# A change to a kernel

A Trainium2 kernel in raw Bass for eight cores. Each change is traced through the code before it is run; then its result is given, and at the end why.

## The inputs

From the reference program:

~~~python
kernel_name = 'mk_sandwich_d1_jaxref_1024_737a38'
~~~

The reference program's inputs, by name, type and shape, before any split over the cores:

~~~text
L0_attn_x: float32 [8, 4096, 1024]
L0_attn_ln1_g: float32 [1024]
L0_attn_ln1_b: float32 [1024]
L0_attn_ln2_g: float32 [1024]
L0_attn_ln2_b: float32 [1024]
L0_attn_Wq: float32 [1024, 1024]
L0_attn_bq: float32 [1024]
L0_attn_Wk: float32 [1024, 1024]
L0_attn_bk: float32 [1024]
L0_attn_Wv: float32 [1024, 1024]
L0_attn_bv: float32 [1024]
L0_attn_Wi: float32 [1024, 1]
L0_attn_bi: float32 [1]
L0_attn_Wf: float32 [1024, 1]
L0_attn_bf: float32 [1]
L0_attn_Wo: float32 [1024, 1024]
L0_attn_bo: float32 [1024]
L0_attn_W1: float32 [1024, 3072]
L0_attn_b1: float32 [3072]
L0_attn_W2: float32 [3072, 1024]
L0_attn_b2: float32 [1024]
L0_ffn_fc1_A: float32 [256, 1024, 64]
L0_ffn_fc1_B: float32 [256, 64, 4096]
L0_ffn_fc2_A: float32 [256, 4096, 64]
L0_ffn_fc2_B: float32 [256, 64, 1024]
L0_ffn_fc1_logits: float32 [256]
L0_ffn_fc2_logits: float32 [256]
~~~

## The kernel

This version passes the check below. Parts that the changes do not touch are left out, as marked.

~~~python
import numpy as np
import ml_dtypes
from contextlib import ExitStack
import concourse.bass as bass
import concourse.mybir as mybir
from concourse.bass_utils import run_bass_kernel_spmd
F32 = mybir.dt.float32
BF16 = mybir.dt.bfloat16
U32 = mybir.dt.uint32
AF = mybir.ActivationFunctionType
ALU = mybir.AluOpType
AX = mybir.AxisListType
f32 = np.float32
S, D, NT = 4096, 1024, 32
HA = 3072
FF = 4096
NEXP, RK, TOPK = 256, 64, 32
EPS = 1e-5
NG = 8
FILL0, PER = 3, 5
SET_LOG, SET_EXP, SET_GELU = "natural_log_exp_and_others", "exp_and_others", "gelu_apprx_tanh_and_others"
class Count:
    def __init__(self, sem):
        self.sem = sem
        self.n = 0
    def up(self):
        self.n += 1
        return self.sem, 1
    def now(self):
        return self.sem, self.n
def build_program():
    nc = bass.Bass("TRN2", target_bir_lowering=False)
    st = ExitStack()
    def din(name, shape, dt=F32):
        return nc.dram_tensor(name, shape, dt, kind="ExternalInput").ap()
    def dint(name, shape, dt=F32):
        return nc.dram_tensor(name, shape, dt).ap()
    def sb(name, shape, dt=F32):
        return st.enter_context(nc.sbuf_tensor(name, shape, dt))[:, :]
    def ps(name, cols, dt=F32):
        return st.enter_context(nc.psum_tensor(name, [128, cols], dt))[:, :]
    def sem(name):
        return st.enter_context(nc.semaphore(name))
    def sems(name, n):
        return [sem(f"{name}_{p}") for p in range(n)]
    x_d = din("x", [S, D])
    wv_d = din("wv", [D, D])
    wo_d = din("wo", [D, D])
    wfi_d = din("wfi", [128, 16])
    w1a_d = din("w1a", [D, HA])
    w2a_d = din("w2a", [HA, D])
    bv_d = din("bv", [1, D])
    bo_d = din("bo", [1, D])
# ... lines 54 to 69 left out
    out_d = nc.dram_tensor("out", [S, D], F32, kind="ExternalOutput").ap()
# ... lines 71 to 78 left out
    H = sb("H", [128, 16384], BF16)
    HT = sb("HT", [128, 4096], BF16)
    HH = sb("HH", [128, 4096], BF16)
    X = sb("X", [128, 8192], BF16)
    Y = sb("Y", [128, 4096], BF16)
# ... lines 84 to 111 left out
    ylt = sb("ylt", [128, 1])
    powc = sb("powc", [128, 1])
    C = ps("C", 1024)
    VO = ps("VO", 1024)
    N = ps("N", 1024)
    M = ps("M", 512)
    T = ps("T", 1024, BF16)
    def fv(region, o, cols):
        return region[:, o:o + 2 * cols].bitcast(F32)
    blk = [W1[:, b * 8192:(b + 1) * 8192] for b in range(3)]
    resw = [W2[:, h * 8192:(h + 1) * 8192] for h in range(2)]
    stg = [fv(W2, 16384 + s * 1024, 512) for s in range(8)] + [fv(W1, 16384 + s * 1024, 512) for s in range(8)]
    tk = fv(H, 0, 2048)
    z = [fv(H, p * 2048, 1024) for p in range(2)]
    bvb, bob = fv(H, 4096, 1024), fv(H, 6144, 1024)
    rst = fv(H, 8192, 1024)
    wst = [H[:, 10240 + s * 512:10752 + s * 512] for s in range(4)]
    xr = [fv(H, 12288 + p * 2048, 1024) for p in range(2)]
    vt = [Y[:, p * 1024:(p + 1) * 1024] for p in range(2)]
    rbf = Y[0:1, 2048:3072]
    Lm = [fv(Y, 3072 + p * 256, 128) for p in range(2)]
    Eb = Y[:, 3584:3712]
    sc = [Y[:, 3712 + p * 128:3840 + p * 128] for p in range(2)]
    brow = Y[0:1, 3968:4096]
    xs = [fv(X, s * 2048, 1024) for s in range(4)]
    hh = [HH[:, i * 1024:(i + 1) * 1024] for i in range(4)]
    hT = [HT[:, c * 512:(c + 1) * 512] for c in range(8)]
    mh = [H[:, j * 512:(j + 1) * 512] for j in range(24)]
    pr = [fv(H, 12288 + s * 1024, 512) for s in range(2)]
    b2b = fv(H, 14336, 1024)
    xbr = [fv(E2, p * 2048, 1024) for p in range(2)]
    xrr = [fv(E2, 4096 + p * 2048, 1024) for p in range(2)]
    y = [fv(Y, p * 2048, 1024) for p in range(2)]
    gh = [H[:, j * 512:(j + 1) * 512] for j in range(32)]
    xn3 = xs[0:2]
    x1r = xs[2:4]
    BK = [C[:, 0:512], C[:, 512:1024], M[:, :]]
    YP = [VO, N]
    def wv_b(c):
        return E1[:, c * 1024:(c + 1) * 1024]
    def wo_b(c):
        return E2[:, c * 1024:(c + 1) * 1024]
    def w1a_piece(n):
        o = (8192, 12288, 16384, 20480, 0, 4096)[n]
        return W1[:, o:o + 4096]
    def w1a(j, c):
        return w1a_piece(j // 4)[:, c * 512 + (j % 4) * 128:c * 512 + (j % 4 + 1) * 128]
    def w2a_piece(q):
        o = (16384, 0, 8192)[q]
        return W2[:, o:o + 8192]
    def w2a(fb, n):
        return w2a_piece(fb // 8)[:, (fb % 8) * 1024 + n * 512:(fb % 8) * 1024 + (n + 1) * 512]
    def w1c_piece(n):
        return W1[:, n * 4096:(n + 1) * 4096] if n < 6 else E1[:, (n - 6) * 4096:(n - 5) * 4096]
    def w1c(j, c):
        return w1c_piece(j // 4)[:, c * 512 + (j % 4) * 128:c * 512 + (j % 4 + 1) * 128]
    def w2c_piece(q):
        return W2[:, q * 8192:(q + 1) * 8192] if q < 3 else E2
    def w2c(fb, n):
        return w2c_piece(fb // 8)[:, (fb % 8) * 1024 + n * 512:(fb % 8) * 1024 + (n + 1) * 512]
    def composed(j):
        k, b = j // 8, j % 8
        if k < 8:
            return w1c_d[:, k * 4096 + b * 512:k * 4096 + (b + 1) * 512]
        fb, n = (k - 8) * 4 + b % 4, b // 4
        return w2c_d[:, fb * 1024 + n * 512:fb * 1024 + (n + 1) * 512]
    def fills(t):
        if t < FILL0 or t > 30:
            return [None] * 5
        if t < 19:
            return [(t - FILL0) * 5 + b for b in range(5)]
        return [80 + (t - 19) * 4 + b for b in range(4)] + [None]
    def slot(u):
        if u < 32:
            return u % 16, u // 16 + 1
        return u % 8, 2 + (u - 32) // 8 + 1
    def ln_source(v):
        if v < 32:
            return x_d[v * 128:(v + 1) * 128, :]
        if v < 64:
            return xb_d[(v - 32) * 128:(v - 31) * 128, :]
        return x1_d[(v - 64) * 128:(v - 63) * 128, :]
    def rows(t_d, u):
        return t_d[u * 128:(u + 1) * 128, :]
    s_ct = sem("s_ct")
    s_cc = sem("s_cc")
    s_bb = sem("s_bb")
    s_wv, s_wo, s_wfi = sem("s_wv"), sem("s_wo"), sem("s_wfi")
    s_dve, s_act = sem("s_dve"), sem("s_act")
    s_tkp, s_tkv, s_tka = sem("s_tkp"), sem("s_tkv"), sem("s_tka")
    s_idx = sem("s_idx")
    s_stg, s_blk, s_cst = sems("s_stg", 16), sems("s_blk", 3), sems("s_cst", 4)
    s_scl, s_cmm, s_cev = sem("s_scl"), sem("s_cmm"), sem("s_cev")
    s_x = sems("s_x", 4)
    s_var, s_rs, s_hh = sem("s_var"), sem("s_rs"), sem("s_hh")
    s_tr, s_te = sem("s_tr"), sem("s_te")
    s_fi, s_zg, s_ln, s_lg = sem("s_fi"), sem("s_zg"), sem("s_ln"), sem("s_lg")
    s_L, s_d, s_E, s_dec, s_sc = sem("s_L"), sem("s_d"), sem("s_E"), sem("s_dec"), sem("s_sc")
    s_m, s_den, s_n = sem("s_m"), sem("s_den"), sem("s_n")
    s_xr, s_xs = sems("s_xr", 2), sems("s_xs", 2)
    s_xin, s_xb = sem("s_xin"), sem("s_xb")
    s_v, s_vt, s_o, s_z, s_th = sem("s_v"), sem("s_vt"), sem("s_o"), sem("s_z"), sem("s_th")
    s_st, s_rst, s_rbf = sem("s_st"), sem("s_rst"), sem("s_rbf")
    s_w1a, s_w2a = sems("s_w1a", 6), sems("s_w2a", 3)
    s_b2b = sem("s_b2b")
    s_mm1, s_p, s_lr, s_mh, s_mm2 = sem("s_mm1"), sem("s_p"), sem("s_lr"), sem("s_mh"), sem("s_mm2")
    s_xbr, s_xrr, s_xb2 = sems("s_xbr", 2), sems("s_xrr", 2), sem("s_xb2")
    s_y, s_yv, s_yr, s_x1 = sem("s_y"), sem("s_yv"), sem("s_yr"), sem("s_x1")
    s_x1s = sems("s_x1s", 2)
    s_w1c, s_w2c = sems("s_w1c", 8), sems("s_w2c", 4)
    s_x3, s_v3, s_r3, s_h3 = sems("s_x3", 2), sem("s_v3"), sem("s_r3"), sem("s_h3")
    s_t3, s_e3 = sem("s_t3"), sem("s_e3")
    s_mm3, s_ge, s_mm4 = sem("s_mm3"), sem("s_ge"), sem("s_mm4")
    s_ov, s_or, s_oy, s_out = sem("s_ov"), sem("s_or"), sem("s_oy"), sem("s_out")
    s_x1r, s_os = sems("s_x1r", 2), sems("s_os", 2)
    dv, ac = Count(s_dve), Count(s_act)
    lrb, gt, osc = tk[:, 0:512], tk[:, 512:1536], tk[:, 1536:1664]
    pair, rk, gm, nm = tk[:, 1664:1672], tk[:, 1680:1684], tk[:, 1684:1686], tk[:, 1686:1688]
    em, mk, emm, tot = tk[:, 1688:1692], tk[:, 1692:1696], tk[:, 1696:1700], tk[:, 1700:1704]
    ssum, sinv = tk[:, 1704:1706], tk[:, 1706:1708]
    slots, rsel, idf = tk[0:32, 1712:1716], tk[0:32, 1728:1792], tk[:, 1792:1824]
    lrow, ctk, sel = rst[0:1, 0:512], tk[:, 1828:1867], tk[0:32, 1872:2016]
    lcol, iota32, kvals, r64 = ctk[:, 0:4], ctk[:, 4:36], ctk[:, 36:38], ctk[:, 38:39]
    hsel, qsel = sel[:, 0:128], sel[:, 128:144]
    with nc.Block() as block:
        @block.sync
        def _(e):
            def load_x(v):
                if v >= 4:
                    e.wait_ge(s_hh, v - 3)
                if 32 <= v < 64:
                    u = v - 32
                    e.wait_ge(s_xs[u % 2], 16 * (u // 2 + 1))
                if v >= 64:
                    u = v - 64
                    e.wait_ge(s_x1s[u % 2], 16 * (u // 2 + 1))
                e.dma_start(xs[v % 4], ln_source(v)).then_inc(s_x[v % 4], 16)
            def load_xr(t):
                if t >= 2:
                    e.wait_ge(s_xs[t % 2], 16 * (t // 2))
                e.dma_start(xr[t % 2], rows(x_d, t)).then_inc(s_xr[t % 2], 16)
            def store_composed(j):
                if j is not None:
                    e.wait_ge(s_cev, j + 1)
                    e.dma_start(composed(j), wst[j % 4]).then_inc(s_cst[j % 4], 16)
            def load_res(u):
                p = u % 2
                if u >= 2:
                    e.wait_ge(s_x1, u - 1)
                e.dma_start(xbr[p], rows(xb_d, u)).then_inc(s_xbr[p], 16)
                e.dma_start(xrr[p], rows(x_d, u)).then_inc(s_xrr[p], 16)
            for out, in_ in ((lrow, lrow_d), (c_ones, onesq_d), (ctk, ctk_d), (sel, sel_d)):
                e.dma_start(out, in_).then_inc(s_ct, 16)
            for v in range(4):
                load_x(v)
            e.dma_start(bfi, bfi_d.partition_broadcast(128)).then_inc(s_cc, 16)
            for out, in_ in ((c_idb, idb_d), (gb, gb_d), (c_tri, tri_d), (c_mstr, mstr_d),
                             (c_onesb, onesb_d), (b1c, b1c_d)):
                e.dma_start(out, in_).then_inc(s_cc, 16)
            e.dma_start(bvb, bv_d.partition_broadcast(128)).then_inc(s_bb, 16)
            e.dma_start(bob, bo_d.partition_broadcast(128)).then_inc(s_bb, 16)
            load_xr(0)
            load_xr(1)
            for v in range(4, 8):
                load_x(v)
            for t in range(NT):
                fl = fills(t)
                q, G = t % 4, t // 4
                store_composed(fl[0])
                e.wait_ge(s_xb, t + 1)
                e.dma_start(rows(xb_d, t), xr[t % 2]).then_inc(s_xs[t % 2], 16)
                for f in fl[1:5]:
                    store_composed(f)
                if t == 1:
                    for i in range(4):
                        load_x(8 + i)
                elif t > 1 and q < 2 and G + 2 <= 9:
                    for i in range(2):
                        load_x(4 * (G + 2) + 2 * q + i)
                if t + 2 < NT:
                    load_xr(t + 2)
            for p in range(2):
                e.wait_ge(s_xs[p], 16 * (NT // 2))
            e.dma_start(b2b, b2a_d.partition_broadcast(128)).then_inc(s_b2b, 16)
            e.wait_ge(s_z, 2 * NT)
            load_res(0)
            load_res(1)
            for p in range(4):
                e.wait_ge(s_cst[p], 16 * 32)
            for n in (6, 7):
                e.dma_start(w1c_piece(n), w1c_d[:, n * 4096:(n + 1) * 4096]).then_inc(s_w1c[n], 16)
            for g in range(NG):
                if g + 2 <= 8:
                    for i in range(4):
                        load_x(32 + 4 * (g + 2) + i)
                if g == 7:
                    e.wait_ge(s_mm1, 24 * NG)
                    for n in range(6):
                        e.dma_start(w1c_piece(n), w1c_d[:, n * 4096:(n + 1) * 4096]).then_inc(s_w1c[n], 16)
                for i in range(4):
                    u = 4 * g + i
                    e.wait_ge(s_x1, u + 1)
                    e.dma_start(rows(x1_d, u), y[u % 2]).then_inc(s_x1s[u % 2], 16)
                    if u + 2 < NT:
                        load_res(u + 2)
            e.wait_ge(s_mm2, NT)
            for q in range(4):
                e.dma_start(w2c_piece(q), w2c_d[:, q * 8192:(q + 1) * 8192]).then_inc(s_w2c[q], 16)
            def load_x3(v):
                if v < 6:
                    e.wait_ge(s_hh, 68)
                else:
                    e.wait_ge(s_h3, v - 5)
                e.dma_start(xn3[v % 2], rows(x1_d, v)).then_inc(s_x3[v % 2], 16)
            def load_x1r(u):
                if u < 2:
                    e.wait_ge(s_hh, 68)
                else:
                    e.wait_ge(s_out, u - 1)
                e.dma_start(x1r[u % 2], rows(x1_d, u)).then_inc(s_x1r[u % 2], 16)
            for p in range(2):
                e.wait_ge(s_x1s[p], 16 * (NT // 2))
            load_x3(4)
            load_x3(5)
            load_x1r(0)
            load_x1r(1)
            for g in range(NG):
                for i in range(4):
                    if 4 * g + 6 + i < NT:
                        load_x3(4 * g + 6 + i)
                for i in range(4):
                    u = 4 * g + i
                    e.wait_ge(s_out, u + 1)
                    e.dma_start(rows(out_d, u), y[u % 2]).then_inc(s_os[u % 2], 16)
                    if u + 2 < NT:
                        load_x1r(u + 2)
            for p in range(2):
                e.wait_ge(s_os[p], 16 * (NT // 2))
        @block.gpsimd
        def _(e):
            def gather_res(w, half, q0=0, q1=16):
                for q in range(q0, q1):
                    u = w * 32 + half * 16 + q
                    p, uses = slot(u)
                    if u >= 32:
                        e.wait_ge(s_scl, max(u - 7, 32))
                    elif u >= 16:
                        e.wait_ge(s_scl, u - 15)
                    e.indirect_dma_start(stg[p], None, a1t_d if w == 0 else b2t_d,
                                         bass.IndirectOffsetOnAxis(idx[:, w * 16 + q:w * 16 + q + 1], 0),
                                         element_offset=half * 512).then_inc(s_stg[p], 16)
            def gather_blk(k):
                w = k // 8
                if k == 2:
                    e.wait_ge(s_scl, 32)
                for q in range(16):
                    if k == 9:
                        if q % 4 == 0:
                            e.wait_ge(s_cmm, 56 + q // 4)
                    elif k >= 2 and q % 2 == 0 and k + q > 2:
                        e.wait_ge(s_cmm, 8 * (k - 2) + q // 2)
                    e.indirect_dma_start(blk[k % 3][:, q * 512:(q + 1) * 512], None, b1t_d if w == 0 else a2t_d,
                                         bass.IndirectOffsetOnAxis(idx[:, w * 16 + q:w * 16 + q + 1], 0),
                                         element_offset=(k % 8) * 512).then_inc(s_blk[k % 3], 16)
            e.memset(powc, -0.5)
            e.wait_ge(s_x[1], 16)
            for c in range(8):
                e.dma_start(wv_b(c), rows(wv_d, c)).then_inc(s_wv, 16)
            e.dma_start(wfi, wfi_d).then_inc(s_wfi, 16)
            for c in range(8):
                e.dma_start(wo_b(c), rows(wo_d, c)).then_inc(s_wo, 16)
            e.wait_ge(s_idx, 1)
            gather_res(0, 0)
            gather_blk(0)
            gather_res(0, 1)
            for k in range(1, 9):
                gather_blk(k)
            gather_res(1, 0, 0, 8)
            gather_blk(9)
            gather_res(1, 0, 8, 16)
            gather_res(1, 1)
            for k in range(10, 12):
                gather_blk(k)
            def load_w1a(n):
                e.dma_start(w1a_piece(n).rearrange("p (c f) -> p c f", c=8),
                            w1a_d.rearrange("(c p) f -> p c f", p=128)[:, :, n * 512:(n + 1) * 512]
                            ).then_inc(s_w1a[n], 16)
            def load_w2a(q):
                e.dma_start(w2a_piece(q).rearrange("p (c f) -> p c f", c=8),
                            w2a_d.rearrange("(c p) f -> p c f", p=128)[:, q * 8:(q + 1) * 8, :]
                            ).then_inc(s_w2a[q], 16)
            e.wait_ge(s_scl, 64)
            load_w2a(0)
            for k in range(12, 16):
                gather_blk(k)
            e.wait_ge(s_cmm, 8 * 14)
            load_w1a(0)
            load_w1a(1)
            e.wait_ge(s_cmm, 8 * 15)
            load_w1a(2)
            load_w1a(3)
            e.wait_ge(s_cmm, 8 * 16)
            load_w1a(4)
            load_w1a(5)
            load_w2a(1)
            load_w2a(2)
            e.wait_ge(s_b2b, 16)
            for u in range(NT):
                p = u % 2
                e.wait_ge(s_xbr[p], 16 * (u // 2 + 1))
                e.tensor_tensor(xbr[p], xbr[p], b2b, op=ALU.add).then_inc(s_xb2, 1)
            def norm3(v):
                e.wait_ge(s_v3, v - 3)
                e.tensor_tensor(rs1[v % 2][:, 0:1], lnt[:, v % 2:v % 2 + 1], powc, op=ALU.pow).then_inc(s_r3, 1)
            for g in range(NG):
                for i in range(4):
                    v = 4 * (g + 1) + i
                    if v < NT:
                        norm3(v)
                for i in range(4):
                    u = 4 * g + i
                    e.wait_ge(s_ov, u + 1)
                    e.tensor_tensor(yrs[u % 2], ylt if u % 2 == 0 else lnt[:, 4:5], powc, op=ALU.pow).then_inc(s_or, 1)
        @block.tensor
        def _(e):
            e.wait_ge(s_ct, 16 * 4)
            e.matmul(C[:, 0:512], c_ones[0:1, :], lrow, start=True, stop=True).then_inc(s_tkp, 1)
            e.wait_ge(s_tkv, 1)
            e.matmul(C[:, 512:516], c_ones, emm, start=True, stop=True).then_inc(s_tkp, 1)
            e.wait_ge(s_tkv, 2)
            for w in range(2):
                for c in range(2):
                    k = 2 * w + c
                    mm = e.matmul(C[0:32, 520 + 2 * w:522 + 2 * w], osc[:, k * 32:(k + 1) * 32],
                                  pair[:, 2 * k:2 * k + 2], start=(c == 0), stop=(c == 1))
            mm.then_inc(s_tkp, 1)
            e.wait_ge(s_tkv, 3)
            e.matmul(C[:, 576:640], hsel, rsel, start=True, stop=True).then_inc(s_tkp, 1)
            def transposes(L, p):
                if p == 0:
                    e.wait_ge(s_hh, 4 * L + 4)
                if L + p > 0:
                    e.wait_ge(s_te, 4 * L + p)
                for c2 in range(2):
                    for i in range(4):
                        tr = e.transpose(T[:, c2 * 512 + i * 128:c2 * 512 + (i + 1) * 128],
                                         hh[i][:, (2 * p + c2) * 128:(2 * p + c2 + 1) * 128], c_idb)
                tr.then_inc(s_tr, 1)
            def gates(G):
                e.wait_ge(s_te, 4 * G + 4)
                if G >= 1:
                    e.wait_ge(s_dec, 4 * G)
                for i in range(4):
                    for c in range(8):
                        mm = e.matmul(M[:, 2 * i:2 * i + 2], hT[c][:, i * 128:(i + 1) * 128],
                                      wfi[:, 2 * c:2 * c + 2], start=(c == 0), stop=(c == 7))
                mm.then_inc(s_fi, 1)
            def value(t):
                e.wait_ge(s_te, 4 * (t // 4) + 4)
                if t == 1:
                    e.wait_ge(s_z, 2)
                if t >= 2:
                    e.wait_ge(s_rst, t - 1)
                for n in range(2):
                    for c in range(8):
                        mm = e.matmul(VO[:, n * 512:(n + 1) * 512], hT[c][:, (t % 4) * 128:(t % 4 + 1) * 128],
                                      wv_b(c)[:, n * 512:(n + 1) * 512], start=(c == 0), stop=(c == 7))
                    mm.then_inc(s_v, 1)
            def ogate(t):
                for n in range(2):
                    e.wait_ge(s_vt, 2 * t + 1 + n)
                    for c in range(8):
                        mm = e.matmul(VO[:, n * 512:(n + 1) * 512], hT[c][:, (t % 4) * 128:(t % 4 + 1) * 128],
                                      wo_b(c)[:, n * 512:(n + 1) * 512], start=(c == 0), stop=(c == 7))
                    mm.then_inc(s_o, 1)
            def decays(t):
                e.wait_ge(s_L, t + 1)
                if t == 0:
                    e.wait_ge(s_zg, 1)
                else:
                    e.wait_ge(s_rst, t)
                e.matmul(M[:, 128:256], Lm[t % 2], c_tri, start=True, stop=True).then_inc(s_d, 1)
            def att_main(t):
                e.wait_ge(s_sc, t + 1)
                e.wait_ge(s_vt, 2 * t + 2)
                e.wait_ge(s_dec, t + 1)
                e.wait_ge(s_zg, min((t + 1) // 4 + 1, 8))
                if t >= 1:
                    e.wait_ge(s_n, t)
                last = t == 0
                e.matmul(N[:, 0:512], sc[t % 2], vt[t % 2][:, 0:512], start=True, stop=last)
                e.matmul(N[:, 512:1024], sc[t % 2], vt[t % 2][:, 512:1024], start=True, stop=last)
                mm = e.matmul(M[:, 8:9], sc[t % 2], c_onesb, start=True, stop=last)
                if t >= 1:
                    e.wait_ge(s_rbf, t)
                    e.matmul(M[:, 8:9], brow, rbd[0:1, :], start=False, stop=True)
                    e.matmul(N[:, 0:512], brow, rbf[:, 0:512], start=False, stop=True)
                    mm = e.matmul(N[:, 512:1024], brow, rbf[:, 512:1024], start=False, stop=True)
                mm.then_inc(s_m, 1)
            def att_state(t):
                e.wait_ge(s_z, 2 * (t + 2))
                e.wait_ge(s_den, t + 1)
                col = sc[t % 2][:, 127:128]
                e.matmul(VO[0:1, 0:512], col, vt[t % 2][:, 0:512], start=True, stop=True)
                e.matmul(VO[0:1, 512:1024], col, vt[t % 2][:, 512:1024], start=True, stop=True)
                e.matmul(M[0:1, 9:10], col, c_onesb, start=True, stop=True).then_inc(s_st, 1)
            def compose(j):
                if j is None:
                    return
                k, b = j // 8, j % 8
                if b == 0:
                    e.wait_ge(s_blk[k % 3], 256 * (k // 3 + 1))
                if b == 0 or b == 4:
                    e.wait_ge(s_scl, 32 * (k // 8) + 16 * (b // 4 + 1))
                if j >= 2:
                    e.wait_ge(s_cev, j - 1)
                for q in range(16):
                    if k < 8:
                        l = resw[b // 4][:, q * 512 + (b % 4) * 128:q * 512 + (b % 4 + 1) * 128]
                        r = blk[k % 3][:, q * 512:(q + 1) * 512]
                    else:
                        l = blk[k % 3][:, q * 512 + (b % 4) * 128:q * 512 + (b % 4 + 1) * 128]
                        r = resw[b // 4][:, q * 512:(q + 1) * 512]
                    mm = e.matmul(C[:, (j % 2) * 512:(j % 2 + 1) * 512], l, r, start=(q == 0), stop=(q == 15))
                mm.then_inc(s_cmm, 1)
            def hidden(g, j):
                jj = 24 * g + j
                if g == 0 and j % 4 == 0:
                    e.wait_ge(s_w1a[j // 4], 16)
                if jj >= 3:
                    e.wait_ge(s_p, jj - 2)
                elif jj == 2:
                    e.wait_ge(s_den, NT)
                else:
                    e.wait_ge(s_cev, 127 + jj)
                for c in range(8):
                    mm = e.matmul(BK[jj % 3], w1a(j, c), hT[c], start=(c == 0), stop=(c == 7))
                mm.then_inc(s_mm1, 1)
            e.wait_ge(s_cc, 16 * 7)
            for p in range(4):
                transposes(0, p)
            e.wait_ge(s_wfi, 16)
            gates(0)
            e.wait_ge(s_wv, 16 * 8)
            value(0)
            decays(0)
            e.wait_ge(s_wo, 16 * 8)
            ogate(0)
            for t in range(NT):
                fl = fills(t)
                q, G = t % 4, t // 4
                if q == 3 and G + 1 < 8:
                    gates(G + 1)
                if t + 1 < NT:
                    value(t + 1)
                compose(fl[0])
                if t == NT - 1:
                    e.wait_ge(s_te, 4 * 8 + 4)
                    hidden(0, 0)
                    hidden(0, 1)
                att_main(t)
                if t + 1 < NT:
                    ogate(t + 1)
                if q == 2:
                    transposes(G + 1, 0)
                compose(fl[1])
                if q == 2:
                    transposes(G + 1, 1)
                compose(fl[2])
                if q == 2:
                    transposes(G + 1, 2)
                if t + 1 < NT:
                    att_state(t)
                compose(fl[3])
                if q == 2:
                    transposes(G + 1, 3)
                if t + 1 < NT:
                    decays(t + 1)
                compose(fl[4])
            for g in range(NG):
                e.wait_ge(s_te, 4 * (8 + g) + 4)
                for j in range(2 if g == 0 else 0, 24):
                    hidden(g, j)
                for i in range(4):
                    u = 4 * g + i
                    if u >= 2:
                        e.wait_ge(s_y, u - 1)
                    elif u == 1:
                        e.wait_ge(s_n, NT)
                    else:
                        e.wait_ge(s_rst, NT - 1)
                    for fb in range(24):
                        if i == 0:
                            e.wait_ge(s_mh, 24 * g + fb + 1)
                        if u == 0 and fb % 8 == 0:
                            e.wait_ge(s_w2a[fb // 8], 16)
                        if fb == 8:
                            transposes(9 + g, i)
                        for n in range(2):
                            mm = e.matmul(YP[u % 2][:, n * 512:(n + 1) * 512], mh[fb][:, i * 128:(i + 1) * 128],
                                          w2a(fb, n), start=(fb == 0), stop=(fb == 23))
                    mm.then_inc(s_mm2, 1)
            def transposes3(L, p):
                if p == 0:
                    e.wait_ge(s_h3, 4 * L)
                if L > 1 or p > 0:
                    e.wait_ge(s_e3, 4 * (L - 1) + p)
                for c2 in range(2):
                    for i in range(4):
                        tr = e.transpose(T[:, c2 * 512 + i * 128:c2 * 512 + (i + 1) * 128],
                                         hh[i][:, (2 * p + c2) * 128:(2 * p + c2 + 1) * 128], c_idb)
                tr.then_inc(s_t3, 1)
            e.wait_ge(s_te, 4 * 16 + 4)
            e.wait_ge(s_p, 24 * NG)
            for g in range(NG):
                if g >= 1:
                    e.wait_ge(s_e3, 4 * g)
                for j in range(32):
                    jj = 32 * g + j
                    if g == 0 and j % 4 == 0:
                        e.wait_ge(s_w1c[j // 4], 16)
                    if jj >= 3:
                        e.wait_ge(s_ge, jj - 2)
                    for c in range(8):
                        mm = e.matmul(BK[jj % 3], w1c(j, c), hT[c], start=(c == 0), stop=(c == 7))
                    mm.then_inc(s_mm3, 1)
                for i in range(4):
                    u = 4 * g + i
                    if u >= 2:
                        e.wait_ge(s_oy, u - 1)
                    else:
                        e.wait_ge(s_y, NT - 1 + u)
                    for fb in range(32):
                        if i == 0:
                            e.wait_ge(s_ge, 32 * g + fb + 1)
                        if u == 0 and fb % 8 == 0:
                            e.wait_ge(s_w2c[fb // 8], 16)
                        if fb == 8 and g + 1 < NG:
                            transposes3(g + 1, i)
                        for n in range(2):
                            mm = e.matmul(YP[u % 2][:, n * 512:(n + 1) * 512], gh[fb][:, i * 128:(i + 1) * 128],
                                          w2c(fb, n), start=(fb == 0), stop=(fb == 31))
                    mm.then_inc(s_mm4, 1)
        @block.vector
        def _(v):
            def bn(xt, st6, out2):
                v.bn_stats(st6[:, 0:6], xt[:, 0:512]).then_inc(*dv.up())
                v.bn_stats(st6[:, 6:12], xt[:, 512:1024]).then_inc(*dv.up())
                v.wait_ge(*dv.now())
                return v.bn_aggr(out2, st6)
            def stats(k):
                L, i = k // 4, k % 4
                v.wait_ge(s_x[k % 4], 16 * (k // 4 + 1))
                if k >= 1:
                    v.wait_ge(s_var, k)
                bn(xs[k % 4], bst, mv[L % 3][:, 2 * i:2 * i + 2]).then_inc(s_var, 1)
            def hhat(k):
                L, i = k // 4, k % 4
                if i == 0:
                    v.wait_ge(s_rs, L + 1)
                    if L >= 1:
                        v.wait_ge(s_tr, 4 * L)
                    if L < 8:
                        v.scalar_tensor_tensor(nmr[L % 3], mv[L % 3].rearrange("p (i k) -> p i k", k=2)[:, :, 0],
                                               -1.0, rs0[L % 3], op0=ALU.mult, op1=ALU.mult)
                v.tensor_scalar(hh[i], xs[i], mv[L % 3][:, 2 * i:2 * i + 1], rs1[L % 3][:, i:i + 1],
                                op0=ALU.subtract, op1=ALU.mult).then_inc(s_hh, 1)
            v.wait_ge(s_ct, 16 * 4)
            v.wait_ge(s_tkp, 1)
            v.tensor_copy(lrb, C[:, 0:512]).then_inc(*dv.up())
            v.wait_ge(*dv.now())
            for k in range(4):
                w = k // 2
                v.tensor_scalar(gt[:, k * 256:(k + 1) * 256], lrb[:, w * 256:(w + 1) * 256], lcol[:, k:k + 1], None,
                                op0=ALU.is_gt).then_inc(*dv.up())
            v.reduce_max(gm, lrb.rearrange("p (w f) -> p w f", w=2), axis=AX.X).then_inc(*dv.up())
            v.wait_ge(*dv.now())
            v.tensor_scalar(nm, gm, -1.0, None, op0=ALU.mult).then_inc(s_tka, 1)
            v.reduce_sum(rk, gt.rearrange("p (k f) -> p k f", k=4), axis=AX.X).then_inc(*dv.up())
            v.wait_ge(*dv.now())
            v.tensor_scalar(mk, rk, float(TOPK), None, op0=ALU.is_lt).then_inc(*dv.up())
            v.wait_ge(*dv.now())
            stats(0)
# ... lines 695 to 730 left out
            def gates_z(G):
                v.wait_ge(s_fi, G + 1)
                if G >= 1:
                    v.wait_ge(s_ln, G)
                v.tensor_tensor(zg, M[:, 0:8], bfi, op=ALU.add).then_inc(s_zg, 1)
            def gates_log(G):
                v.wait_ge(s_ln, G + 1)
                v.wait_ge(s_zg, G + 1)
                v.scalar_tensor_tensor(lg[G % 2], zg, 0.0, lgb, op0=ALU.min, op1=ALU.subtract).then_inc(s_lg, 1)
                v.wait_ge(s_lg, G + 1)
            def decay_rows(t):
                G, i = t // 4, t % 4
                if t >= 2:
                    v.wait_ge(s_d, t - 1)
                v.tensor_scalar(Lm[t % 2], c_mstr, lg[G % 2][:, 2 * i:2 * i + 1], None, op0=ALU.mult).then_inc(s_L, 1)
            def value(t):
                if t >= 2:
                    v.wait_ge(s_st, t - 1)
                for n in range(2):
                    v.wait_ge(s_v, 2 * t + n + 1)
                    v.tensor_tensor(vt[t % 2][:, n * 512:(n + 1) * 512], VO[:, n * 512:(n + 1) * 512],
                                    bvb[:, n * 512:(n + 1) * 512], op=ALU.add).then_inc(s_vt, 1)
            def ogate(t):
                if t >= 2:
                    v.wait_ge(s_xb, t - 1)
                for n in range(2):
                    v.wait_ge(s_o, 2 * t + n + 1)
                    v.tensor_tensor(z[t % 2][:, n * 512:(n + 1) * 512], VO[:, n * 512:(n + 1) * 512],
                                    bob[:, n * 512:(n + 1) * 512], op=ALU.add).then_inc(s_z, 1)
            def scores(t):
                v.wait_ge(s_E, t + 1)
                if t >= 2:
                    v.wait_ge(s_st, t - 1)
                v.tensor_tensor(sc[t % 2], Eb, c_tri, op=ALU.mult).then_inc(s_sc, 1)
            def attend(t):
                v.wait_ge(s_m, t + 1)
                v.tensor_scalar(den[:, 0:1], M[:, 8:9], 2.0, 2e-6, op0=ALU.mult, op1=ALU.add).then_inc(s_den, 1)
                v.wait_ge(s_den, t + 1)
                v.reciprocal(den[:, 1:2], den[:, 0:1]).then_inc(*dv.up())
                v.wait_ge(s_th, t + 1)
                v.scalar_tensor_tensor(z[t % 2], z[t % 2], 1.0, N, op0=ALU.add, op1=ALU.mult).then_inc(s_n, 1)
                v.wait_ge(s_n, t + 1)
                v.wait_ge(*dv.now())
                v.wait_ge(s_xin, t + 1)
                v.scalar_tensor_tensor(xr[t % 2], z[t % 2], den[:, 1:2], xr[t % 2],
                                       op0=ALU.mult, op1=ALU.add).then_inc(s_xb, 1)
            def state(t):
                v.wait_ge(s_st, t + 1)
                v.wait_ge(s_dec, t + 1)
                if t == 0:
                    v.tensor_copy(rst[0:1, :], VO[0:1, :]).then_inc(*dv.up())
                    v.tensor_copy(rsd[0:1, :], M[0:1, 9:10]).then_inc(s_rst, 1)
                else:
                    dc = dcy[0:1, t % 2:t % 2 + 1]
                    v.scalar_tensor_tensor(rst[0:1, :], rst[0:1, :], dc, VO[0:1, :],
# ... lines 786 to 831 left out
            def row_sum(u):
                p = u % 2
                v.wait_ge(s_mm2, u + 1)
                v.wait_ge(s_xb2, u + 1)
                if u >= 2:
                    v.wait_ge(s_x1s[p], 16 * (u // 2))
                v.tensor_tensor(y[p], YP[p], xbr[p], op=ALU.add).then_inc(s_y, 1)
                v.wait_ge(s_y, u + 1)
                if u >= 1:
                    v.wait_ge(s_yv, u)
                bn(y[p], yst, ymv[p]).then_inc(s_yv, 1)
            def row_out(u):
                p = u % 2
                v.wait_ge(s_yr, u + 1)
                v.tensor_scalar(y[p], y[p], ymv[p][:, 0:1], yrs[p], op0=ALU.subtract, op1=ALU.mult).then_inc(*dv.up())
                v.wait_ge(*dv.now())
                v.wait_ge(s_xrr[p], 16 * (u // 2 + 1))
                v.tensor_tensor(y[p], y[p], xrr[p], op=ALU.add).then_inc(s_x1, 1)
# ... lines 850 to 865 left out
            def stats3(k):
                v.wait_ge(s_x3[k % 2], 16 * ((k - 4) // 2 + 1))
                bn(xn3[k % 2], bst, mv[0][:, 2 * (k % 2):2 * (k % 2) + 2]).then_inc(*dv.up())
                v.wait_ge(*dv.now())
                v.tensor_scalar(lnt[:, k % 2:k % 2 + 1], mv[0][:, 2 * (k % 2) + 1:2 * (k % 2) + 2], EPS, None,
                                op0=ALU.add).then_inc(s_v3, 1)
            def hhat3(k):
                L, i = k // 4, k % 4
                v.wait_ge(s_r3, k - 3)
                if i == 0:
                    if L >= 2:
                        v.wait_ge(s_t3, 4 * (L - 1))
                    else:
                        v.wait_ge(s_tr, 68)
                v.tensor_scalar(hh[i], xn3[k % 2], mv[0][:, 2 * (k % 2):2 * (k % 2) + 1], rs1[k % 2][:, 0:1],
                                op0=ALU.subtract, op1=ALU.mult).then_inc(s_h3, 1)
            def columns3(L, p):
                v.wait_ge(s_t3, 4 * (L - 1) + p + 1)
                v.tensor_copy(HT[:, p * 1024:(p + 1) * 1024], T).then_inc(s_e3, 1)
            def out_stats(u):
                p = u % 2
                v.wait_ge(s_mm4, u + 1)
                bn(YP[p], yst, ymv[p]).then_inc(*dv.up())
                v.wait_ge(*dv.now())
                v.tensor_scalar(ylt if p == 0 else lnt[:, 4:5], ymv[p][:, 1:2], EPS, None, op0=ALU.add).then_inc(s_ov, 1)
            def out_rows(u):
                p = u % 2
                v.wait_ge(s_or, u + 1)
                if u >= 2:
                    v.wait_ge(s_os[p], 16 * (u // 2))
                else:
                    v.wait_ge(s_x1s[p], 16 * (NT // 2))
                v.tensor_scalar(y[p], YP[p], ymv[p][:, 0:1], yrs[p], op0=ALU.subtract, op1=ALU.mult).then_inc(s_oy, 1)
                v.wait_ge(s_oy, u + 1)
                v.wait_ge(s_x1r[p], 16 * (u // 2 + 1))
                v.tensor_tensor(y[p], y[p], x1r[p], op=ALU.add).then_inc(s_out, 1)
# ... lines 902 to 914 left out
        def _(a):
# ... lines 916 to 920 left out
            def scale(u):
                w, half, q = u // 32, u // 16 % 2, u % 16
                if w == 1 and q == 0:
                    a.wait_ge(s_cmm, 60 if half == 0 else 64)
                p, uses = slot(u)
                a.wait_ge(s_stg[p], 16 * uses)
                a.activation(resw[half][:, q * 512:(q + 1) * 512], stg[p], AF.Copy,
                             scale=s_all[:, w * 16 + q:w * 16 + q + 1]).then_inc(s_scl, 1)
            def evacuate(j):
# ... lines 930 to 932 left out
                if j >= 4:
                    a.wait_ge(s_cst[j % 4], 16 * (j // 4))
                a.activation(wst[j % 4], C[:, (j % 2) * 512:(j % 2 + 1) * 512], AF.Copy).then_inc(s_cev, 1)
                if j < 3:
# ... lines 937 to 941 left out
            def rstd(L):
                a.wait_ge(s_var, 4 * L + 4)
                var = mv[L % 3].rearrange("p (i k) -> p i k", k=2)[:, :, 1]
                a.activation(lnt[:, 0:4], var, AF.Ln, bias=f32(EPS)).then_inc(*ac.up())
                if L < 8:
                    a.activation(lnt[:, 4:8], var, AF.Ln, scale=f32(1.0 + EPS), bias=f32(EPS * EPS)).then_inc(*ac.up())
                    a.wait_ge(*ac.now())
                    a.activation(rs0[L % 3], lnt[:, 0:4], AF.Exp, scale=f32(-0.5)).then_inc(*ac.up())
                    a.activation(rs1[L % 3], lnt[:, 4:8], AF.Exp, scale=f32(-0.5)).then_inc(s_rs, 1)
                else:
                    a.wait_ge(*ac.now())
                    a.activation(rs1[L % 3], lnt[:, 0:4], AF.Exp, scale=f32(-0.5)).then_inc(s_rs, 1)
            def columns(L, p):
                o = 0 if L < 8 else 16
                a.wait_ge(s_tr, 4 * L + p + 1)
                for c2 in range(2):
                    c = 2 * p + c2
                    if L < 16:
                        i = a.activation(hT[c], T[:, c2 * 512:(c2 + 1) * 512], AF.Identity,
                                         scale=gb[:, o + c:o + c + 1], bias=gb[:, o + 8 + c:o + 9 + c])
                    else:
                        i = a.activation(hT[c], T[:, c2 * 512:(c2 + 1) * 512], AF.Copy)
                i.then_inc(s_te, 1)
            def gates_log(G):
                a.wait_ge(s_zg, G + 1)
                if G >= 1:
                    a.wait_ge(s_lg, G)
                a.activation(lga, zg, AF.Abs).then_inc(*ac.up())
                a.wait_ge(*ac.now())
                a.activation(lga, lga, AF.Exp, scale=f32(-1.0)).then_inc(*ac.up())
                a.wait_ge(*ac.now())
                a.activation(lgb, lga, AF.Ln, bias=f32(1.0)).then_inc(s_ln, 1)
# ... lines 974 to 987 left out
            def x_norm(t):
                L, i = t // 4, t % 4
                a.wait_ge(s_hh, 4 * L + 1)
                a.wait_ge(s_xr[t % 2], 16 * (t // 2 + 1))
                a.activation(xr[t % 2], xr[t % 2], AF.Identity, scale=rs0[L % 3][:, i:i + 1],
                             bias=nmr[L % 3][:, i:i + 1]).then_inc(s_xin, 1)
            def tanh(t):
                a.wait_ge(s_z, 2 * t + 2)
                a.activation(z[t % 2], z[t % 2], AF.Tanh, scale=f32(0.5)).then_inc(s_th, 1)
# ... lines 997 to 1039 left out
            def y_rstd(u):
                p = u % 2
                a.wait_ge(s_yv, u + 1)
                if u >= 2:
                    a.wait_ge(s_x1, u - 1)
                a.activation(ylt, ymv[p][:, 1:2], AF.Ln, bias=f32(EPS)).then_inc(*ac.up())
                a.wait_ge(*ac.now())
                a.activation(yrs[p], ylt, AF.Exp, scale=f32(-0.5)).then_inc(s_yr, 1)
            a.preload_act_table_set(SET_LOG)
            def square(jj):
                a.wait_ge(s_lr, jj + 1)
                a.activation(mh[jj % 24], pr[jj % 2], AF.Square).then_inc(s_mh, 1)
            a.wait_ge(s_xs[0], 16 * (NT // 2))
            for p in range(4):
                a.wait_ge(s_cst[p], 16 * 32)
            for g in range(NG):
                for j in range(24):
# ... lines 1057 to 1081 left out
def _host_common(inputs):
# ... lines 1083 to 1088 left out
    return {
# ... lines 1090 to 1097 left out
        "bfi": np.ascontiguousarray(np.tile(bfi, 4).reshape(1, 8).astype(np.float32)),
# ... lines 1099 to 1118 left out
def kernel(**inputs):
    _ = (inputs["L0_attn_Wq"], inputs["L0_attn_bq"],
         inputs["L0_attn_Wk"], inputs["L0_attn_bk"])
    x = np.asarray(inputs["L0_attn_x"], dtype=np.float32)
    common = _host_common(inputs)
    nc = build_program()
    in_maps = [dict(common, x=np.ascontiguousarray(x[c])) for c in range(8)]
    res = run_bass_kernel_spmd(nc, in_maps, core_ids=list(range(8)))
    return np.stack([np.asarray(res.results[c]["out"]) for c in range(8)], axis=0)
~~~

## The check

Each version is built for the chip and then run in the instruction-level simulator with its race detector on. The run must end, and the outputs must be finite and agree with the reference within bounds. A version can fail by a data race, a semaphore race, a deadlock, NaN or inf, wrong values, a read of memory that it has not written, or a refusal by the build. The simulator fills memory that was never written with NaN and refuses most reads of bytes that still belong to an earlier tile.

## Change 1, to the kernel above

~~~diff
--- before.py
+++ after.py
@@ -196,11 +196,11 @@
     s_ct = sem("s_ct")
     s_cc = sem("s_cc")
     s_bb = sem("s_bb")
-    s_wv, s_wo, s_wfi = sem("s_wv"), sem("s_wo"), sem("s_wfi")
+    s_wv, s_wo, s_wfi = sems("s_wv", 2), sems("s_wo", 2), sem("s_wfi")
     s_dve, s_act = sem("s_dve"), sem("s_act")
     s_tkp, s_tkv, s_tka = sem("s_tkp"), sem("s_tkv"), sem("s_tka")
     s_idx = sem("s_idx")
-    s_stg, s_blk, s_cst = sems("s_stg", 16), sems("s_blk", 3), sems("s_cst", 4)
+    s_stg, s_blk, s_cst = sems("s_stg", 16), [sems(f"s_blk{b}", 4) for b in range(3)], sems("s_cst", 4)
     s_scl, s_cmm, s_cev = sem("s_scl"), sem("s_cmm"), sem("s_cev")
     s_x = sems("s_x", 4)
     s_var, s_rs, s_hh = sem("s_var"), sem("s_rs"), sem("s_hh")
@@ -212,7 +212,7 @@
     s_xin, s_xb = sem("s_xin"), sem("s_xb")
     s_v, s_vt, s_o, s_z, s_th = sem("s_v"), sem("s_vt"), sem("s_o"), sem("s_z"), sem("s_th")
     s_st, s_rst, s_rbf = sem("s_st"), sem("s_rst"), sem("s_rbf")
-    s_w1a, s_w2a = sems("s_w1a", 6), sems("s_w2a", 3)
+    s_w1a, s_w2a = sems("s_w1a", 4), sems("s_w2a", 2)
     s_b2b = sem("s_b2b")
     s_mm1, s_p, s_lr, s_mh, s_mm2 = sem("s_mm1"), sem("s_p"), sem("s_lr"), sem("s_mh"), sem("s_mm2")
     s_xbr, s_xrr, s_xb2 = sems("s_xbr", 2), sems("s_xrr", 2), sem("s_xb2")
@@ -268,9 +268,12 @@
             for out, in_ in ((c_idb, idb_d), (gb, gb_d), (c_tri, tri_d), (c_mstr, mstr_d),
                              (c_onesb, onesb_d), (b1c, b1c_d)):
                 e.dma_start(out, in_).then_inc(s_cc, 16)
+            e.wait_ge(s_x[3], 16)
             e.dma_start(bvb, bv_d.partition_broadcast(128)).then_inc(s_bb, 16)
             e.dma_start(bob, bo_d.partition_broadcast(128)).then_inc(s_bb, 16)
             load_xr(0)
+            for p in range(2):
+                e.wait_ge(s_wv[p], 64)
             load_xr(1)
             for v in range(4, 8):
                 load_x(v)
@@ -357,6 +360,9 @@
                         e.wait_ge(s_scl, max(u - 7, 32))
                     elif u >= 16:
                         e.wait_ge(s_scl, u - 15)
+                    if q >= q0 + 4:
+                        pp, pu = slot(u - 4)
+                        e.wait_ge(s_stg[pp], 16 * pu)
                     e.indirect_dma_start(stg[p], None, a1t_d if w == 0 else b2t_d,
                                          bass.IndirectOffsetOnAxis(idx[:, w * 16 + q:w * 16 + q + 1], 0),
                                          element_offset=half * 512).then_inc(s_stg[p], 16)
@@ -370,16 +376,22 @@
                             e.wait_ge(s_cmm, 56 + q // 4)
                     elif k >= 2 and q % 2 == 0 and k + q > 2:
                         e.wait_ge(s_cmm, 8 * (k - 2) + q // 2)
+                    if q >= 4:
+                        e.wait_ge(s_blk[k % 3][q % 4], 64 * (k // 3) + 16 * (q // 4))
                     e.indirect_dma_start(blk[k % 3][:, q * 512:(q + 1) * 512], None, b1t_d if w == 0 else a2t_d,
                                          bass.IndirectOffsetOnAxis(idx[:, w * 16 + q:w * 16 + q + 1], 0),
-                                         element_offset=(k % 8) * 512).then_inc(s_blk[k % 3], 16)
+                                         element_offset=(k % 8) * 512).then_inc(s_blk[k % 3][q % 4], 16)
             e.memset(powc, -0.5)
             e.wait_ge(s_x[1], 16)
-            for c in range(8):
-                e.dma_start(wv_b(c), rows(wv_d, c)).then_inc(s_wv, 16)
             e.dma_start(wfi, wfi_d).then_inc(s_wfi, 16)
             for c in range(8):
-                e.dma_start(wo_b(c), rows(wo_d, c)).then_inc(s_wo, 16)
+                if c >= 2:
+                    e.wait_ge(s_wv[c % 2], 16 * (c // 2))
+                e.dma_start(wv_b(c), rows(wv_d, c)).then_inc(s_wv[c % 2], 16)
+            for c in range(8):
+                e.wait_ge(*((s_wv[c], 64) if c < 2 else (s_wo[c % 2], 16 * (c // 2))))
+                e.dma_start(wo_b(c), rows(wo_d, c)).then_inc(s_wo[c % 2], 16)
+            e.wait_ge(s_wo[0], 64)
             e.wait_ge(s_idx, 1)
             gather_res(0, 0)
             gather_blk(0)
@@ -393,13 +405,17 @@
             for k in range(10, 12):
                 gather_blk(k)
             def load_w1a(n):
-                e.dma_start(w1a_piece(n).rearrange("p (c f) -> p c f", c=8),
-                            w1a_d.rearrange("(c p) f -> p c f", p=128)[:, :, n * 512:(n + 1) * 512]
-                            ).then_inc(s_w1a[n], 16)
+                for c in range(8):
+                    if n + c // 4 >= 1:
+                        e.wait_ge(s_w1a[c % 4], 16 * (2 * n + c // 4))
+                    e.dma_start(w1a_piece(n)[:, c * 512:(c + 1) * 512],
+                                rows(w1a_d, c)[:, n * 512:(n + 1) * 512]).then_inc(s_w1a[c % 4], 16)
             def load_w2a(q):
-                e.dma_start(w2a_piece(q).rearrange("p (c f) -> p c f", c=8),
-                            w2a_d.rearrange("(c p) f -> p c f", p=128)[:, q * 8:(q + 1) * 8, :]
-                            ).then_inc(s_w2a[q], 16)
+                for b in range(8):
+                    if q + b // 2 >= 1:
+                        e.wait_ge(s_w2a[b % 2], 16 * (4 * q + b // 2))
+                    e.dma_start(w2a_piece(q)[:, b * 1024:(b + 1) * 1024],
+                                rows(w2a_d, 8 * q + b)).then_inc(s_w2a[b % 2], 16)
             e.wait_ge(s_scl, 64)
             load_w2a(0)
             for k in range(12, 16):
@@ -520,7 +536,8 @@
                     return
                 k, b = j // 8, j % 8
                 if b == 0:
-                    e.wait_ge(s_blk[k % 3], 256 * (k // 3 + 1))
+                    for p in range(4):
+                        e.wait_ge(s_blk[k % 3][p], 64 * (k // 3 + 1))
                 if b == 0 or b == 4:
                     e.wait_ge(s_scl, 32 * (k // 8) + 16 * (b // 4 + 1))
                 if j >= 2:
@@ -537,7 +554,8 @@
             def hidden(g, j):
                 jj = 24 * g + j
                 if g == 0 and j % 4 == 0:
-                    e.wait_ge(s_w1a[j // 4], 16)
+                    for p in range(4):
+                        e.wait_ge(s_w1a[p], 32 * (j // 4 + 1))
                 if jj >= 3:
                     e.wait_ge(s_p, jj - 2)
                 elif jj == 2:
@@ -552,10 +570,12 @@
                 transposes(0, p)
             e.wait_ge(s_wfi, 16)
             gates(0)
-            e.wait_ge(s_wv, 16 * 8)
+            for p in range(2):
+                e.wait_ge(s_wv[p], 64)
             value(0)
             decays(0)
-            e.wait_ge(s_wo, 16 * 8)
+            for p in range(2):
+                e.wait_ge(s_wo[p], 64)
             ogate(0)
             for t in range(NT):
                 fl = fills(t)
@@ -604,7 +624,8 @@
                         if i == 0:
                             e.wait_ge(s_mh, 24 * g + fb + 1)
                         if u == 0 and fb % 8 == 0:
-                            e.wait_ge(s_w2a[fb // 8], 16)
+                            for p in range(2):
+                                e.wait_ge(s_w2a[p], 64 * (fb // 8 + 1))
                         if fb == 8:
                             transposes(9 + g, i)
                         for n in range(2):
~~~

### Trace

1. Hunks in order.
   - Semaphores: `s_wv` and `s_wo` become pairs, `s_blk` becomes three lists of four, `s_w1a` goes from 6 to 4 and `s_w2a` from 3 to 2.
   - Sync: a wait on `s_x[3]` is placed before the `bvb` load, and waits on both `s_wv` before `load_xr(1)`.
   - `gather_res`: a wait on `s_stg` four gathers back. `gather_blk`: a wait on the sub-semaphore `q % 4`, and the increment goes there.
   - gpsimd start: `wfi` moves first, the `wv` and `wo` loads are chained, and a wait on `s_wo[0]` is added.
   - `load_w1a` and `load_w2a` become eight DMAs each with chained waits.
   - PE: `compose`, `hidden`, the `wv`/`wo` waits and the `s_w2a` waits take the new totals.

2. Semaphore space. The printed list held 129: for example 16 for `s_stg`, 8 + 4 for `s_w1c` and `s_w2c`. The change adds 1 + 1 + 9 - 2 - 1 = 8, so 137 in all. The Trainium skill's overview gives 256 per NeuronCore. The generated names `s_blk0_0` to `s_blk2_3` collide with nothing printed.

3. Sync start. Does `e.wait_ge(s_x[3], 16)` ever block for good? `load_x(3)` stands earlier on the same queue and waits on nothing for v < 4. The next increment of `s_x[3]`, from `load_x(7)`, is issued after this wait, so only one DMA can meet it.
   The wait on `s_wv[p] >= 64` needs gpsimd to issue eight `wv` loads. Before these gpsimd needs only `s_x[1] >= 16`, and `load_x(1)` is already issued. No cycle: gpsimd needs nothing that stands later on the sync queue until `s_idx`, which comes after all `wv` loads.

4. `s_idx` itself. Its producer is in lines left out. The top-k chain printed uses `s_ct`, `s_tkp` and `stats`, whose loads 0 to 3 are issued before the new waits; the constants on `s_cc` are as well. Even a producer needing `bvb`, `load_xr(0)` or `load_xr(1)` finds them released once `wv` lands, which does not depend on `s_idx`.

5. `wv` chain. c=0 and c=1 issue freely. c=2 waits `s_wv[0] >= 16`, so chunk 0 has landed; c=3 waits `s_wv[1] >= 16`; c=6 waits `s_wv[0] >= 48`, which is chunks 0, 2 and 4; c=7 likewise on the other. Each semaphore has one DMA in flight, so partial completions of two transfers cannot fill one count, the danger the Trainium skill's DMA page describes. Totals are 4 * 16 = 64 on each, equal to the waits on PE and sync.

6. `wo` chain. c=0 waits `s_wv[0] >= 64`, c=1 waits `s_wv[1] >= 64`; the conditional indexes `s_wv[c]` only for c < 2. c=2 waits `s_wo[0] >= 16`, c=7 waits `s_wo[1] >= 48`. PE waits 64 on both. The lone gpsimd wait on `s_wo[0]` leaves chunk 7 perhaps in flight. Is anything after it dependent on chunk 7? The gathers write `stg` and `blk`, which lie in W1 and W2, not E2; `ogate(0)` is preceded by PE's own wait on `s_wo[1]`. That is harmless.
   `wfi` issued first keeps its own `s_wfi`, and PE waits 16 before `gates(0)`.

7. `gather_res`. Does `slot(u - 4)` name a gather already issued, with the right count? w=0, half=0, u=4: `slot(0)` = (0, 1), wait 16. u=20: `slot(16)` = (0, 2), wait 32. w=1, u=36: `slot(32)` = (0, 3), wait 48. The split call with q0=8 begins waiting at q=12, u=44: `slot(40)` = (0, 4), wait 64. Last, u=63: `slot(59)` = (3, 2+3+1=6), wait 96. Slot 3 was used by u = 3, 19, 35, 43, 51, 59, six uses, so 96 holds. The next use of a slot is issued later on this queue, so no other increment can meet these waits.

8. `gather_blk` inside one k. Sixteen gathers over four sub-semaphores give 64 each per k. k=0: q=4 waits `s_blk[0][0] >= 16`, q=15 waits `s_blk[0][3] >= 48`. k=9: base 64 * 3 = 192 after k = 0, 3, 6; q=4 waits 208, q=15 waits 240. k=15: base 320, total 384. Every count matches its issues.

9. Between k and k+3. Could k=3, q=0 add to `s_blk[0][0]` while q=12 of k=0 is still in flight? There is no new wait for q < 4. But k=3, q=0 satisfies `k >= 2 and q % 2 == 0 and k + q > 2` and waits `s_cmm >= 8`, so all composes of k=0 finished, and these came after PE waited for 64 on all four. k=9, q=0 waits `s_cmm >= 56`, all composes of k=6. k=15, q=0 waits 104, all of k=12. The same lines guard the overwritten block bytes. k=2 skips the q=0 wait but has no earlier user of `s_blk[2]`, and waits `s_scl >= 32` for the staging that shares W1 from 16384.

10. PE `compose`. At b=0 it waits `64 * (k // 3 + 1)` on four: 64 for k=0, 256 for k=9, 384 for k=15, each the full total. The remaining b of that k follow in queue order. The loop variable `p` shadows nothing used there.

11. `load_w1a`. For n=0, c=4 waits `s_w1a[0] >= 16`; n=1, c=0 waits 32; n=5, c=7 waits `s_w1a[3] >= 176`, being eleven done. PE waits `32 * (j // 4 + 1)`: 32 for piece 0, 192 for piece 5. The pieces are issued 0 to 5 in order, so the cumulative count identifies the piece, with one DMA in flight per semaphore. `rows(w1a_d, c)[:, n*512:...]` is [128, 512], partition p reading row c*128+p, into columns c*512: the layout the former rearrange gave and `w1a(j, c)` reads. A casting DMA (fp32 source, bf16 weights) is legal on gpsimd under the DMA page.

12. W1 bytes before these writes: pieces 0 and 1 (8192 to 16383) follow `s_cmm >= 112`, ending k=13; pieces 2 and 3 follow 120; 4 and 5 follow 128. All eight DMAs of a piece stand after the same wait.

13. `load_w2a`. q=0, b=2 waits 16; q=1, b=0 waits 64; q=2, b=7 waits `s_w2a[1] >= 176`. PE waits 64, 128, 192. Rows reach 8*2+7 = 23, the last of 3072/128 = 24. Columns b*1024 match `w2a(fb, n)`. Piece 0 overlays staging after `s_scl >= 64`; pieces 1 and 2 overlay `resw` after 128 composes.

14. Deadlock again: PE at t=31 enters `hidden(0, 0)` before `att_main(31)` and needs piece 0. The last compose, j=127, is at t=30, so `s_cmm` has no unmet dependence on t=31. Every new gpsimd wait is on its own earlier DMA.

15. Left-out lines (evacuate, state, parts of ACT) are not judged; no printed consumer keeps an old name or count. The riskiest access is the reuse of `s_blk[k % 3][q % 4]` at q < 4 of the next k, closed by `e.wait_ge(s_cmm, 8 * (k - 2) + q // 2)`. No fault was found; the forecast is a pass.

Verdict before the run: it passes the check (chance of passing: 92 in 100).

### Result

The version passed the check. It also gave the right result on a Trainium2 chip.

## Why change 1 passed

A near version failed with a semaphore race:

~~~text
SemaphoreRace: Pool (I-987) waits for semaphore $103 s_wv >= 16, which can be met by Pool (I-984) (incremented it to 16) and also by Pool (I-986) (incremented it to 48): on hardware the wait may pass after either.
~~~

From that version to this one (the hunks that bear on the fault; 5 others are left out):

~~~diff
--- before.py
+++ after.py
@@ -197,9 +197,9 @@
     s_cc = sem("s_cc")
     s_bb = sem("s_bb")
-    s_wv, s_wo, s_wfi = sem("s_wv"), sem("s_wo"), sem("s_wfi")
+    s_wv, s_wo, s_wfi = sems("s_wv", 2), sems("s_wo", 2), sem("s_wfi")
     s_dve, s_act = sem("s_dve"), sem("s_act")
     s_tkp, s_tkv, s_tka = sem("s_tkp"), sem("s_tkv"), sem("s_tka")
     s_idx = sem("s_idx")
-    s_stg, s_blk, s_cst = sems("s_stg", 16), sems("s_blk", 3), sems("s_cst", 4)
+    s_stg, s_blk, s_cst = sems("s_stg", 16), [sems(f"s_blk{b}", 4) for b in range(3)], sems("s_cst", 4)
     s_scl, s_cmm, s_cev = sem("s_scl"), sem("s_cmm"), sem("s_cev")
     s_x = sems("s_x", 4)
@@ -273,5 +273,6 @@
             e.dma_start(bob, bo_d.partition_broadcast(128)).then_inc(s_bb, 16)
             load_xr(0)
-            e.wait_ge(s_wv, 16 * 8)
+            for p in range(2):
+                e.wait_ge(s_wv[p], 64)
             load_xr(1)
             for v in range(4, 8):
@@ -377,22 +378,19 @@
                         e.wait_ge(s_cmm, 8 * (k - 2) + q // 2)
                     if q >= 4:
-                        e.wait_ge(s_blk[k % 3], 256 * (k // 3) + 16 * (q - 3))
+                        e.wait_ge(s_blk[k % 3][q % 4], 64 * (k // 3) + 16 * (q // 4))
                     e.indirect_dma_start(blk[k % 3][:, q * 512:(q + 1) * 512], None, b1t_d if w == 0 else a2t_d,
                                          bass.IndirectOffsetOnAxis(idx[:, w * 16 + q:w * 16 + q + 1], 0),
-                                         element_offset=(k % 8) * 512).then_inc(s_blk[k % 3], 16)
+                                         element_offset=(k % 8) * 512).then_inc(s_blk[k % 3][q % 4], 16)
             e.memset(powc, -0.5)
             e.wait_ge(s_x[1], 16)
             e.dma_start(wfi, wfi_d).then_inc(s_wfi, 16)
             for c in range(8):
-                if c >= 3:
-                    e.wait_ge(s_wv, 16 * (c - 2))
-                e.dma_start(wv_b(c), rows(wv_d, c)).then_inc(s_wv, 16)
+                if c >= 2:
+                    e.wait_ge(s_wv[c % 2], 16 * (c // 2))
+                e.dma_start(wv_b(c), rows(wv_d, c)).then_inc(s_wv[c % 2], 16)
             for c in range(8):
-                if c < 3:
-                    e.wait_ge(s_wv, 16 * (c + 6))
-                else:
-                    e.wait_ge(s_wo, 16 * (c - 2))
-                e.dma_start(wo_b(c), rows(wo_d, c)).then_inc(s_wo, 16)
-            e.wait_ge(s_wo, 16 * 6)
+                e.wait_ge(*((s_wv[c], 64) if c < 2 else (s_wo[c % 2], 16 * (c // 2))))
+                e.dma_start(wo_b(c), rows(wo_d, c)).then_inc(s_wo[c % 2], 16)
+            e.wait_ge(s_wo[0], 64)
             e.wait_ge(s_idx, 1)
             gather_res(0, 0)
@@ -571,8 +571,10 @@
             e.wait_ge(s_wfi, 16)
             gates(0)
-            e.wait_ge(s_wv, 16 * 8)
+            for p in range(2):
+                e.wait_ge(s_wv[p], 64)
             value(0)
             decays(0)
-            e.wait_ge(s_wo, 16 * 8)
+            for p in range(2):
+                e.wait_ge(s_wo[p], 64)
             ogate(0)
             for t in range(NT):
~~~

The easiest place to break is the chained weight load on gpsimd, where each wait names an earlier DMA on a semaphore that later DMAs also raise. The deciding rule comes from the message and agrees with the Trainium skill's DMA page: DMAs on one queue may complete out of order, so a wait for a partial count is sound only if each increment that it does not count is ordered after the wait or after the increments that it counts.

The near version put every `wv` load on one semaphore. At c=3 it waited `e.wait_ge(s_wv, 16 * (c - 2))`, that is 16, with loads c=0, 1 and 2 in flight. The message says that I-984 (to 16) or I-986 (to 48) can meet the wait; these are likely c=0 and c=2.

The passing version keeps one DMA in flight per semaphore: `if c >= 2:` with `e.wait_ge(s_wv[c % 2], 16 * (c // 2))`. At c=2, `s_wv[0]` has only chunk 0 outstanding, so 16 has one source. At c=7, 48 on `s_wv[1]` means chunks 1, 3 and 5. `s_blk[k % 3][q % 4]` follows the same pattern, and PE waits for 64 on both `s_wv`.

In the near version PE's `e.wait_ge(s_wv, 16 * 8)` still needed all eight loads, so its loose waits likely only weakened pacing (not run).

The trace in hindsight. The forecast was right. Step 5 decided it: one DMA in flight per semaphore, so two transfers cannot fill one count, which is the hazard that the near version's message reports. Steps 8 and 9 carry the same test to `s_blk`, including the reuse at k=3, 9 and 15. Recounted and correct: 137 semaphores, 96 in step 7, 208, 240 and 384 in step 8, and 176 and 192 in steps 11 and 13.



Step 4 leans on the unprinted producer of `s_idx`, and says so. The result settles that doubt and step 14's deadlock question for this version.

To carry over. When waits on DMA counts are added to throttle a queue, check for each wait how many DMAs on that semaphore can be in flight; a partial count is sound only if each increment that it leaves out is ordered after the wait or after the increments that it counts.
